# A change to a kernel

A Trainium2 kernel in raw Bass. Each change is traced through the code before it is run; then its result is given, and at the end why.

## The inputs

From the reference program:

~~~python
kernel_name = 'mk_seq_preln_d2_jaxref_r8_08bd29'
~~~

The reference program's inputs, by name, type and shape:

~~~text
L0_attn_x: float32 [4, 512, 128]
L0_attn_w_qkv: float32 [128, 384]
L0_attn_scale: float32 [16, 1, 1]
L0_attn_w_out: float32 [128, 128]
L0_attn_b_out: float32 [128]
L0_ffn_router_w: float32 [128, 16]
L0_ffn_router_b: float32 [16]
L0_ffn_w1: float32 [16, 128, 256]
L0_ffn_b1: float32 [16, 256]
L0_ffn_w2: float32 [16, 256, 128]
L0_ffn_b2: float32 [16, 128]
L1_attn_W_attn: float32 [3072, 128]
L1_attn_b_attn: float32 [3072]
L1_attn_W_proj: float32 [128, 1024]
L1_attn_b_proj: float32 [128]
L1_ffn_w_router: float32 [128, 8]
L1_ffn_w1: float32 [8, 128, 512]
L1_ffn_b1: float32 [8, 512]
L1_ffn_w2: float32 [8, 512, 128]
L1_ffn_b2: float32 [8, 128]
~~~

## The kernel

This version passes the check below. Parts that the changes do not touch are left out, as marked.

~~~python
import math
from contextlib import ExitStack
import numpy as np
import concourse.bass as bass
from concourse import mybir
F32 = mybir.dt.float32
F32R = mybir.dt.float32r
ALU = mybir.AluOpType
ACT = mybir.ActivationFunctionType
AX = mybir.AxisListType
P = 128
EPS = 1e-5
MASKED = 1e37
FLOOR = 1e36
TAKEN = -3e38
SENTINEL = 1e37
NCONST = 15
def apart(eng, passed):
    eng.sem_inc(passed, 1)
def need(eng, sem, value):
    if isinstance(value, int) and value <= 0:
        return
    eng.wait_ge(sem, value)
class Steps:
    def __init__(self, eng, sem, it, per, before=0, per_trip=None):
        self.eng, self.sem, self.per, self.n = eng, sem, per, 0
        self.ranked = {}
        self.base = it * (per if per_trip is None else per_trip) + before
    def inc(self, ins):
        ins.then_inc(self.sem, 1)
        self.n += 1
    def wait(self, n=None):
        self.eng.wait_ge(self.sem, self.base + (self.n if n is None else n))
    def close(self):
        assert self.n == self.per, (self.n, self.per)
def build(nc, a, out):
    B, N, C = a["x"].shape
    NT = N // P
    T = B * NT
    H = 16
    D1 = a["wv1"].shape[1] // H
    TOT = P * NT * (NT + 1) // 2
    OFF = [P * i * (i + 1) // 2 for i in range(NT)]
    SLOTS = H * NT
    E0, _, I0 = a["w1_0"].shape
    E1, _, I1 = a["w1_1"].shape
    with ExitStack() as ctx:
        def sb(name, shape, dt=F32):
            return ctx.enter_context(nc.sbuf_tensor(name, shape, dt))
        def sem(name):
            return ctx.enter_context(nc.semaphore(name))
# ... lines 52 to 68 left out
        rb0 = sb("rb0", [P, E0])
        rw1 = sb("rw1", [P, E1])
        b1t0 = sb("b1t0", [P, E0 * I0 // P])
        b1t1 = sb("b1t1", [P, E1 * I1 // P])
        b2s0 = sb("b2s0", [E0, C])
        b2s1 = sb("b2s1", [E1, C])
        banks = [ctx.enter_context(nc.psum_tensor(f"bank{i}", [P, 512], F32)) for i in range(8)]
        x_loaded = sem("x_loaded")
        const_loaded = sem("const_loaded")
        consts = sem("consts")
        passed = sem("passed")
        CONST_LOADS = [
            (scale_in, a["scale_rows"]), (bo0, a["b_out"].partition_broadcast(P)),
            (bo1, a["b_proj"].partition_broadcast(P)), (bv1, a["b_v"].partition_broadcast(P)),
            (bqk_in, a["b_qk"]), (rw0, a["router_w"]), (rb0, a["router_b"].partition_broadcast(P)),
            (rw1, a["w_router"]), (b1t0, a["b1_0"]), (b1t1, a["b1_1"]), (b2s0, a["b2_0"]),
            (b2s1, a["b2_1"]), (headrow, a["headrow"]),
        ]
        with nc.Block() as block:
            @block.sync
            def _(sp):
                xd = a["x"].rearrange("b (t p) c -> p (b t) c", p=P)
                for q in range(4):
                    sp.dma_start(x_tok[:, q * T // 4:(q + 1) * T // 4, :],
                                 xd[:, q * T // 4:(q + 1) * T // 4, :]).then_inc(x_loaded, 16)
            @block.scalar
            def _(act):
                for dst, src in CONST_LOADS:
                    act.dma_start(dst[:], src).then_inc(const_loaded, 16)
            @block.gpsimd
            def _(pool):
                c = Steps(pool, consts, 0, NCONST)
                for t, v in ((ident, 0.0), (strict, 1.0), (ones, 1.0), (notdiag, 1.0), (pen0, 0.0),
                             (rneg, -1.0), (causal, 0.0)):
                    c.inc(pool.memset(t[:], v))
                c.wait()
                last = slice(N - P, N)
                def select(t, cmp, fill, base, chan, step):
                    c.inc(pool.affine_select(out=t, in_=t, compare_op=cmp, fill=fill, base=base,
                                             pattern=[[step, P]], channel_multiplier=chan))
                select(ident[:], ALU.not_equal, 1.0, 0, 1, -1)
                select(strict[:], ALU.is_gt, 0.0, 0, -1, 1)
                select(notdiag[:], ALU.not_equal, 0.0, 0, 1, -1)
                select(pen0[:, last], ALU.is_gt, MASKED, 0, 1, -1)
                select(rneg[:, last], ALU.is_gt, 0.0, 0, 1, -1)
                select(causal[:, last], ALU.is_ge, -MASKED, 0, 1, -1)
                c.wait()
                pool.wait_ge(const_loaded, 16 * len(CONST_LOADS))
                c.inc(pool.tensor_scalar(scale0[:], scale_in[:], -1.0, None, ALU.mult))
                c.inc(pool.tensor_scalar(bqs[:], bqk_in[:, 0, :], -1.0 / math.sqrt(D1), None, ALU.mult))
                c.wait()
                c.close()
        def attention(layer):
            L1 = layer == 1
            with ExitStack() as at:
                def sbt(name, shape, dt=F32):
                    return at.enter_context(nc.sbuf_tensor(f"{name}{layer}", shape, dt))
                def s_(name):
                    return at.enter_context(nc.semaphore(f"{name}{layer}"))
                UNITS = H if L1 else 4
                PER = H // UNITS
                NCH = H * D1 // P if L1 else 1
                VW = D1 if L1 else 32
                AHEAD = 4
                NP = 8
                LOS = 2 if L1 else 4
                TURN = 8
                BIAS = 4
                EXP = 3
                LAG = 2
                PTB = 4
                OUTS = ((3, (0, 1)), (6, (2, 3))) if L1 else ((3, (0, 1, 2, 3)),)
                V_SLOTS = (18, 22, 26, 30, 42, 46, 50, 54) if L1 else (18, 42)
                XB_SLOT = 54 if L1 else 40
                NV = len(V_SLOTS)
                NO = len(OUTS)
                GROUP = 2 * NT if L1 else SLOTS
                OEV = SLOTS // GROUP
                SUMS = 2 * NT if L1 else PER * NT
                HG = GROUP // NT
                HR = P // HG
                R_T, R_Q, R_K, R_S, R_D, R_TOP, R_PEN, R_ADJ = 9, 10, 11, 12, 16, 20, 59, 60
                NB = 3 + 2 * NT if L1 else 1
                st = sbt("st", [P, T, 6])
                mv = sbt("mv", [P, T, 2])
                ve = sbt("ve", [P, T])
                sd = sbt("sd", [P, T])
                rs = sbt("rs", [P, T])
                xn = sbt("xn", [P, NT, C])
                wq = sbt("wq", [P, UNITS, P])
                wk = sbt("wk", [P, UNITS, P])
                wv = sbt("wv", [P, H * D1 if L1 else C])
                wo = sbt("wo", [P, NCH, C])
                xb_next = sbt("xb_next", [P, N])
                xb = sbt("xb", [P, N])
                q_full = sbt("q_full", [P, N])
                k_full = sbt("k_full", [P, N])
                q_hi = sbt("q_hi", [P, 2, N], F32R)
                q_lo = sbt("q_lo", [P, 2, N], F32R) if L1 else None
                k_st = sbt("k_st", [P, 2, N], F32R)
                q_head = None if L1 else sbt("q_head", [P, 2, N], F32R)
                v_st = sbt("v_st", [P, NT, H * VW])
                probs = sbt("probs", [P, NP, N])
                rowmin = sbt("rowmin", [P, NP])
                rsum = sbt("rsum", [P, 2 * SUMS])
                rinv = sbt("rinv", [P, NT, HG])
                rinv_wide = sbt("rinv_wide", [P, NT, P])
                rb = sbt("spread_inv", [P, N])
                pt = sbt("pt", [P, PTB, N])
                yt = sbt("yt", [P, NCH, N])
                if L1:
                    adj = sbt("adj", [P, TOT])
                    rq_full = sbt("rq_full", [P, N])
                    rk_full = sbt("rk_full", [P, N])
                    rq_hi = sbt("rq_hi", [P, N], F32R)
                    rq_lo = sbt("rq_lo", [P, N], F32R)
                    rk_st = sbt("rk_st", [P, N], F32R)
                    rl = sbt("relu", [P, NT, N])
                    w0 = sbt("w0", [P, NT, N + 8])
                    w1 = sbt("w1", [P, NT, N + 8])
                    top = sbt("top", [P, NT, 8])
                    KEEP = max(1, int(N * 0.2)) - 1
                    PAD = -KEEP % 8
                    ROUNDS = (KEEP + PAD) // 8
                s_bank = banks[0:2]
                t_bank = banks[2:4]
                turn_bank = banks[4]
                n_bank = banks[5]
                o_bank = banks[6:8] if L1 else [banks[6]]
                w_loaded = s_("w_loaded")
                preset = s_("preset")
                dve_step = s_("dve_step")
                var_ready = s_("var_ready")
                root_ready = s_("root_ready")
                xn_ready = s_("xn_ready")
                n_filled = s_("n_filled")
                n_read = s_("n_read")
                xb_ready = s_("xb_ready")
                v_proj = s_("v_proj")
                v_ready = s_("v_ready")
                q_proj = s_("q_proj")
                k_proj = s_("k_proj")
                q_copied = s_("q_copied")
                k_copied = s_("k_copied")
                q_rounded = s_("q_rounded")
                k_rounded = s_("k_rounded")
                lo_ready = s_("lo_ready")
                head_ready = s_("head_ready")
                scores = s_("scores")
# ... lines 218 to 235 left out
                def need(eng, sem, value):
                    if isinstance(value, int) and value <= 0:
                        return
                    eng.wait_ge(sem, value + (sem.name in from_one))
                def start(eng, sems):
                    for sem in sems:
                        eng.sem_inc(sem, 1)
                def unit_at(s):
                    h, i = divmod(s, NT)
                    if i or h % PER:
                        return None
                    return h // PER + (2 if L1 else 1)
                def outs_before(b, s):
                    return (b + s // SLOTS - 1) * NO + sum(o < s % SLOTS for o, _ in OUTS)
                def values_before(b, s):
                    n = (b + s // SLOTS) * NV + NV // 2 + sum(v < s % SLOTS for v in V_SLOTS)
                    return min(n, B * NV) if isinstance(n, int) else n
                def copied_by_dve(m):
                    return m % NT in () if L1 else m % NT == 3
                def pt_wait(eng, b, m):
                    h, i = divmod(m, NT)
                    per = sum(copied_by_dve(j) for j in range(NT))
                    by_dve = sum(copied_by_dve(j) for j in range(i + 1))
                    if copied_by_dve(m):
                        need(eng, pt_dve, (b * H + h) * per + by_dve)
                    else:
                        need(eng, pt_act, (b * H + h) * (NT - per) + i + 1 - by_dve)
                def turn_free(pe, b, s):
                    need(pe, x_ready, outs_before(b, s))
                    need(pe, v_ready, values_before(b, s))
                def pe_q(pe, b, u):
                    if not L1 or u % UNITS == 0:
                        need(pe, xb_ready, b + u // UNITS + 1)
                    need(pe, k_copied, b * UNITS + u)
                    pe.matmul(turn_bank[:], wq[:, u % UNITS, :], xb[:], start=True, stop=True).then_inc(q_proj, 1)
                def pe_k(pe, b, u):
                    need(pe, q_copied, b * UNITS + u + 1)
                    pe.matmul(turn_bank[:], wk[:, u % UNITS, :], xb[:], start=True, stop=True).then_inc(k_proj, 1)
                def pe_value(pe, n, j, units):
                    need(pe, k_copied, units)
# ... lines 276 to 291 left out
                def pe_out(pe, n, part):
                    _, tiles = OUTS[part]
                    need(pe, o_ready, (n + 1) * OEV)
                    need(pe, x_ready, n * NO + part)
                    if not (isinstance(n, int) and n == B - 1):
                        need(pe, k_copied, n * UNITS + unit_after(SLOTS + OUTS[part][0]))
                    for i in tiles:
                        for ch in range(NCH):
                            mm = pe.matmul(turn_bank[:, i * P:(i + 1) * P], yt[:, ch, i * P:(i + 1) * P],
                                           wo[:, ch, :], start=(ch == 0), stop=(ch == NCH - 1))
                    mm.then_inc(out_proj, 1)
                def pe_next_x(pe, n):
                    need(pe, xn_ready, n + 1)
                    need(pe, n_read, n * NB)
                    for i in range(NT):
                        mm = pe.transpose(n_bank[:, i * P:(i + 1) * P], xn[:, i, :], ident[:])
                    mm.then_inc(n_filled, 1)
                def pe_rank_unit(pe, n, k):
                    need(pe, n_read, n * NB + k)
                    w = wq if k == 1 else wk
                    pe.matmul(n_bank[:], w[:, 0, :], xb_next[:], start=True, stop=True).then_inc(n_filled, 1)
                def pe_rank_scores(pe, n, i):
                    need(pe, n_read, n * NB + 3 + i)
                    if i == 0:
                        need(pe, rank_lo, 2 * n + 2)
                    K, rows = P * (i + 1), slice(i * P, (i + 1) * P)
                    pe.matmul(n_bank[:, 0:K], rq_hi[:, rows], rk_st[:, 0:K], start=True, stop=False)
                    pe.matmul(n_bank[:, 0:K], rq_lo[:, rows], rk_st[:, 0:K], start=False, stop=True)\
                        .then_inc(n_filled, 1)
                def pe_decay(pe, n, i):
                    need(pe, n_read, n * NB + 3 + NT + i)
                    need(pe, relu_ready, n * NT + i + 1)
                    diag = slice(P * i, P * (i + 1))
                    mm = pe.matmul(n_bank[:, diag], strict[:], rl[:, i, diag], start=True, stop=True)
                    if i:
                        pe.matmul(n_bank[:, 0:P * i], strict[:], rl[:, i, 0:P * i], start=True, stop=False,
                                  skip_group_check=True)
                    for r in range(i):
                        mm = pe.matmul(n_bank[:, 0:P * (r + 1)], ones[:], rl[:, r, 0:P * (r + 1)],
                                       start=False, stop=(r == i - 1), skip_group_check=True)
                    mm.then_inc(n_filled, 1)
                def pe_score(pe, b, m):
                    h, i = divmod(m, NT)
                    u = h // PER
                    K = P * (i + 1)
                    dst = s_bank[m % 2][:, 0:K]
                    rows = slice(i * P, (i + 1) * P)
                    need(pe, biased, b * SLOTS + m - 1)
                    if i == 0:
                        need(pe, lo_ready, b * UNITS * LOS + LOS * (u + 1))
                    if L1:
                        pe.matmul(dst, q_hi[:, u % 2, rows], k_st[:, u % 2, 0:K], start=True, stop=False)
                        mm = pe.matmul(dst, q_lo[:, u % 2, rows], k_st[:, u % 2, 0:K], start=False, stop=True)
                    else:
                        if i == 0:
                            need(pe, head_ready, b * H + h + 1)
                        mm = pe.matmul(dst, q_head[:, h % 2, rows], k_st[:, u % 2, 0:K], start=True, stop=True)
                    mm.then_inc(scores, 1)
                def pe_transpose(pe, b, s):
                    need(pe, exped, b * SLOTS + s + 1)
                    pt_wait(pe, b, s - 2)
                    for kb in range(s % NT + 1):
                        mm = pe.transpose(t_bank[s % 2][:, kb * P:(kb + 1) * P],
                                          probs[:, s % NP, kb * P:(kb + 1) * P], ident[:])
                    mm.then_inc(transposed, 1)
                def pe_spread(pe, b, n):
                    need(pe, widened, b * OEV + n + 1)
                    need(pe, spread_copied, b * OEV + n)
                    need(pe, o_ready, b * OEV + n)
                    bank = o_bank[(n + 1) % 2] if L1 else banks[7]
                    for i in range(NT):
                        mm = pe.transpose(bank[:, i * P:(i + 1) * P], rinv_wide[:, i, :], ident[:])
                    mm.then_inc(spread, 1)
                def pe_pv(pe, b, s):
                    h, i = divmod(s % SLOTS, NT)
                    pt_wait(pe, b, s)
                    if s % SLOTS == 0:
                        need(pe, v_ready, (b + s // SLOTS) * NV + NV // 2)
                    if s % SLOTS == SLOTS // 2:
                        need(pe, v_ready, (b + 1) * NV)
                    if s % GROUP == 0:
                        need(pe, o_ready, b * OEV + s // GROUP - (1 if L1 else 0))
                        if L1:
                            need(pe, spread_copied, b * OEV + s // GROUP)
                    bank = o_bank[s // GROUP % 2] if L1 else o_bank[0]
                    row = (h % 2) * D1 if L1 else 32 * (h // 4)
                    for kb in range(i + 1):
                        first = kb == 0 and (L1 or (i == 0 and h % 4 == 0))
                        last = kb == i and (L1 or h % 4 == 3)
                        mm = pe.matmul(bank[row:row + VW, i * P:(i + 1) * P],
                                       v_st[:, kb, h * VW:(h + 1) * VW],
                                       pt[:, s % PTB, kb * P:(kb + 1) * P],
                                       start=first, stop=last, skip_group_check=True)
                    mm.then_inc(pv_done, 1)
                def pe_slots(pe, b, slots, last):
                    for s in slots:
                        if s < SLOTS and not last and s >= TURN:
                            if s == R_T:
                                pe_next_x(pe, b + 1)
                            if L1 and s == R_Q:
                                pe_rank_unit(pe, b + 1, 1)
                            if L1 and s == R_K:
                                pe_rank_unit(pe, b + 1, 2)
                            if L1 and R_S <= s < R_S + NT:
                                pe_rank_scores(pe, b + 1, s - R_S)
                            if L1 and R_D <= s < R_D + NT:
                                pe_decay(pe, b + 1, s - R_D)
                        for k, product in ((0, pe_q), (1, pe_k)):
                            u = unit_at(s - k)
                            if s >= k and u is not None and (u < UNITS or not last):
                                if k == 0:
                                    turn_free(pe, b, s)
                                product(pe, b, u)
                        if s in V_SLOTS:
                            j = V_SLOTS.index(s)
                            if j < NV // 2:
                                pe_value(pe, b, j + NV // 2, b * UNITS + min(unit_after(s), UNITS if last else 99))
                            elif not last:
                                pe_value(pe, b + 1, j - NV // 2, b * UNITS + unit_after(s))
                        for part, (o, _) in enumerate(OUTS):
                            if s == SLOTS + o:
                                pe_out(pe, b, part)
                        if s + AHEAD < SLOTS or not last:
                            pe_score(pe, b, s + AHEAD)
                        if 0 <= s and (s < SLOTS or not last):
                            pe_transpose(pe, b, s)
                        if s >= LAG and (s - LAG < SLOTS or not last):
                            pe_pv(pe, b, s - LAG)
                        if s >= 0 and s % GROUP == GROUP - 1 and (s < SLOTS or not last):
                            pe_spread(pe, b, s // GROUP)
                def unit_after(s):
                    h = s // NT
                    return h // PER + (2 if L1 else 1) + 1
                def pe_program(pe):
                    start(pe, (pv_done, spread, out_proj))
                    pe.wait_ge(w_loaded, 64)
                    pe_next_x(pe, 0)
                    if L1:
                        pe_rank_unit(pe, 0, 1)
                        pe_rank_unit(pe, 0, 2)
                        for i in range(NT):
                            pe_rank_scores(pe, 0, i)
                        for i in range(NT):
                            pe_decay(pe, 0, i)
                    for u in range(unit_at(0)):
                        pe_q(pe, 0, u)
                        pe_k(pe, 0, u)
                    for j in range(NV // 2):
                        pe_value(pe, 0, j, unit_at(0))
                    pe_slots(pe, 0, range(-AHEAD, TURN), False)
                    with pe.Fori(0, B - 1) as b:
                        pe_slots(pe, b, range(TURN, SLOTS + TURN), False)
                    pe_slots(pe, B - 1, range(TURN, SLOTS + TURN), True)
                def dve_stats(dve, c):
                    for t in range(T):
                        c.inc(dve.bn_stats(st[:, t, :], x_tok[:, t, :]))
                    c.wait()
                    for t in range(T):
                        c.inc(dve.bn_aggr(mv[:, t, :], st[:, t, :]))
                    c.wait()
                    dve.tensor_scalar(ve[:], mv[:, :, 1], EPS, None, ALU.add).then_inc(var_ready, 1)
                    dve.wait_ge(root_ready, 1)
                    c.inc(dve.reciprocal(rs[:], sd[:]))
                    c.wait()
                def dve_norm(dve, n):
                    need(dve, n_filled, (n - 1) * NB + 1)
                    for i in range(NT):
                        t = bass.ds(n * NT + i, 1)
                        ins = dve.tensor_scalar(xn[:, i, :], x_tok[:, t, :].rearrange("p a c -> p (a c)"),
                                                mv[:, t, 0:1].rearrange("p a c -> p (a c)"), rs[:, t],
                                                ALU.subtract, ALU.mult)
                    ins.then_inc(xn_ready, 1)
                def dve_relu(dve, c, n, i):
                    K = P * (i + 1)
                    need(dve, n_filled, n * NB + 4 + i)
                    dve.scalar_tensor_tensor(out=rl[:, i, 0:K], in0=n_bank[:, 0:K], scalar=0.0,
                                             in1=rneg[:, N - K:N], op0=ALU.min, op1=ALU.mult).then_inc(n_read, 1)
                    need(dve, n_read, n * NB + 4 + i)
                    dve.memset(rl[:, i, 0:1], 0.0).then_inc(relu_ready, 1)
                def dve_decay(dve, c, n, i):
                    K = P * (i + 1)
                    need(dve, n_filled, n * NB + 4 + NT + i)
                    dve.scalar_tensor_tensor(out=w0[:, i, 0:K], in0=n_bank[:, 0:K], scalar=-1.0,
                                             in1=causal[:, N - K:N], op0=ALU.mult, op1=ALU.add).then_inc(n_read, 1)
                RANKING = [(r, i, take) for r in range(ROUNDS) for take in (False, True)
                           for i in range(NT)] if L1 else []
                def dve_rank(dve, c, k):
                    r, i, take = RANKING[k]
                    src = w0 if r == 0 else w1
                    W = P * (i + 1) + PAD
                    if r or take:
                        c.wait(c.ranked[i])
                        apart(dve, passed)
                    if take:
                        c.inc(dve.match_replace(out=w1[:, i, 0:W], in_to_replace=top[:, i, :],
                                                in_values=src[:, i, 0:W], imm_value=TAKEN))
                    else:
                        c.inc(dve.max(top[:, i, :], src[:, i, 0:W]))
                    c.ranked[i] = c.n
                def dve_penalty(dve, c):
                    c.wait()
                    for i in range(NT):
                        K = P * (i + 1)
                        c.inc(dve.tensor_scalar(w1[:, i, 0:K], w1[:, i, 0:K], TAKEN / 2, MASKED, ALU.is_gt, ALU.mult))
                    c.wait()
                    for i in range(NT):
                        blk = w1[:, i, P * i:P * (i + 1)]
                        c.inc(dve.tensor_tensor(blk, blk, notdiag[:], ALU.mult))
                def dve_adj(dve, c, n):
                    need(dve, biased, n * SLOTS)
                    apart(dve, passed)
                    c.wait()
                    for i in range(NT):
                        K = P * (i + 1)
                        c.inc(dve.tensor_tensor(adj[:, OFF[i]:OFF[i] + K], w1[:, i, 0:K], w0[:, i, 0:K], ALU.subtract))
                    c.wait()
                RANK_STEPS = ROUNDS * 2 * NT + 3 * NT if L1 else 0
# ... lines 509 to 523 left out
                def dve_round(dve, b, u):
                    need(dve, q_copied, b * UNITS + u + 1)
                    need(dve, scores, b * SLOTS + (u - 1) * PER * NT)
                    dve.tensor_copy(q_hi[:, u % 2, :], q_full[:]).then_inc(q_rounded, 1)
                def dve_head(dve, b, h):
                    need(dve, lo_ready, (b * UNITS + h // PER + 1) * LOS)
                    need(dve, scores, b * SLOTS + (h - 1) * NT)
                    dve.tensor_scalar(q_head[:, h % 2, :], q_hi[:, h // PER % 2, :].bitcast(F32),
                                      headrow[:, h % PER:h % PER + 1], None, ALU.mult).then_inc(head_ready, 1)
                def dve_bias(dve, b, m):
                    K = P * (m % NT + 1)
                    k = m % NP
                    need(dve, scores, b * SLOTS + m + 1)
                    need(dve, transposed, b * SLOTS + m - NP + 1)
                    apart(dve, passed)
                    bias = adj[:, OFF[m % NT]:OFF[m % NT] + K] if L1 else pen0[:, N - K:N]
                    dve.tensor_tensor_reduce(probs[:, k, 0:K], s_bank[m % 2][:, 0:K], bias, 1.0, FLOOR,
                                             ALU.add, ALU.min, rowmin[:, k:k + 1]).then_inc(biased, 1)
                def dve_copy(dve, b, s):
                    K = P * (s % NT + 1)
                    need(dve, transposed, b * SLOTS + s + 1)
                    need(dve, pv_done, b * SLOTS + s + 1 - PTB)
                    dve.tensor_copy(pt[:, s % PTB, 0:K], t_bank[s % 2][:, 0:K]).then_inc(pt_dve, 1)
                def dve_invert(dve, c, b, g):
# ... lines 548 to 552 left out
                    else:
                        need(dve, spread, b * OEV)
                        c.inc(dve.tensor_scalar(src, src, 0.5, None, ALU.max))
                        c.wait()
                        dst = rinv[:, :, g * PER:(g + 1) * PER]
                    dve.reciprocal(dst, src.rearrange("p (h i) -> p i h", i=NT)).then_inc(inverted, 1)
                    if (g + 1) * SUMS % GROUP == 0:
                        need(dve, inverted, b * (SLOTS // SUMS) + g + 1)
                        dve.tensor_copy(rinv_wide[:].rearrange("p i (h r) -> p i h r", r=HR),
                                        rinv[:].unsqueeze(3).to_broadcast([P, NT, HG, HR])).then_inc(widened, 1)
                def dve_outputs(dve, b, n):
                    need(dve, pv_done, b * SLOTS + (n + 1) * GROUP)
                    need(dve, spread_copied, b * OEV + n + 1)
                    need(dve, out_proj, b * NO)
                    dve.tensor_tensor(yt[:, n, :], o_bank[n % len(o_bank)][:], rb[:], ALU.mult).then_inc(o_ready, 1)
                def dve_add(dve, c, n, part):
                    _, tiles = OUTS[part]
                    need(dve, out_proj, n * NO + part + 1)
                    k = len(tiles)
                    xs = x_tok[:, bass.ds(n * NT + tiles[0], k), :]
                    o = turn_bank[:, tiles[0] * P:(tiles[-1] + 1) * P].rearrange("p (t c) -> p t c", c=C)
                    c.inc(dve.tensor_tensor(xs, xs, o, ALU.add))
                    c.wait()
                    bo = bo1 if L1 else bo0
                    dve.tensor_tensor(xs, xs, bo[:].unsqueeze(1).to_broadcast([P, k, C]), ALU.add).then_inc(x_ready, 1)
                def dve_slots(dve, c, b, slots, last):
                    for s in slots:
                        for part, (o, _) in enumerate(OUTS):
                            if s == SLOTS + o + 1:
                                dve_add(dve, c, b, part)
                        if not last and L1 and s == R_ADJ:
                            dve_adj(dve, c, b + 1)
                        if s + BIAS >= 0 and (s + BIAS < SLOTS or not last):
                            dve_bias(dve, b, s + BIAS)
                        if s == TURN and not last:
                            dve_norm(dve, b + 1)
                        u = unit_at(s - 1)
                        if s >= 1 and u is not None and (u < UNITS or not last):
                            dve_round(dve, b, u)
                        if not L1 and s >= 0 and s % NT == 1 and (s // NT + 2 < H or not last):
                            dve_head(dve, b, s // NT + 2)
                        if s >= 0 and copied_by_dve(s) and (s < SLOTS or not last):
                            dve_copy(dve, b, s)
                        if s >= GROUP and s % GROUP == LAG:
                            dve_outputs(dve, b, s // GROUP - 1)
                        if s - 1 in V_SLOTS:
                            j = V_SLOTS.index(s - 1)
                            if j < NV // 2:
                                dve_value(dve, b, j + NV // 2)
                            elif not last:
                                dve_value(dve, b + 1, j - NV // 2)
                        if 0 <= s < SLOTS and s % SUMS == SUMS - 2:
                            dve_invert(dve, c, b, s // SUMS)
                        if s >= SLOTS and s % SUMS == SUMS - 2 and not last:
                            dve_invert(dve, c, b + 1, s % SLOTS // SUMS)
                        if not last and L1 and s >= TURN:
                            if R_S <= s < R_S + NT:
                                dve_relu(dve, c, b + 1, s - R_S)
                            if R_D <= s < R_D + NT:
                                dve_decay(dve, c, b + 1, s - R_D)
                            if s == R_TOP:
                                need(dve, n_read, (b + 2) * NB)
                                apart(dve, passed)
                            for k in range(len(RANKING)):
                                if s == R_TOP + k * (R_PEN - R_TOP) // len(RANKING):
                                    dve_rank(dve, c, k)
                            if s == R_PEN:
                                dve_penalty(dve, c)
                def dve_program(dve):
                    start(dve, (x_ready, o_ready, inverted))
                    if L1:
                        for i in range(NT):
                            K = P * (i + 1)
# ... lines 626 to 635 left out
                    if L1:
                        for i in range(NT):
                            dve_relu(dve, c, 0, i)
                        for i in range(NT):
                            dve_decay(dve, c, 0, i)
                    for u in range(unit_at(0)):
                        dve_round(dve, 0, u)
                    if not L1:
                        dve_head(dve, 0, 0)
                        dve_head(dve, 0, 1)
                    for j in range(NV // 2):
                        dve_value(dve, 0, j)
                    if L1:
# ... lines 649 to 653 left out
                        dve_adj(dve, c, 0)
                    dve_slots(dve, c, 0, range(-AHEAD, TURN), False)
                    c.close()
                    tail = NO + (0 if L1 else SLOTS // SUMS)
# ... lines 658 to 663 left out
                    c = Steps(dve, dve_step, B - 1, tail, head, per)
                    dve_slots(dve, c, B - 1, slots, True)
                    c.close()
                def act_next_x(act, n):
                    need(act, n_filled, n * NB + 1)
                    need(act, v_proj, n * NV - NV // 2)
                    need(act, xb_ready, n)
                    act.activation(xb_next[:], n_bank[:], ACT.Copy).then_inc(n_read, 1)
                def act_rank_q(act, n):
                    need(act, n_filled, n * NB + 2)
                    act.activation(rq_full[:], n_bank[:], ACT.Identity, bias=bqs[:, 0:1],
                                   scale=-1.0 / math.sqrt(D1)).then_inc(n_read, 1)
                    need(act, n_read, n * NB + 2)
                    act.activation(rq_hi[:], rq_full[:], ACT.Copy).then_inc(rank_q, 1)
                def act_rank_k(act, n):
                    need(act, n_filled, n * NB + 3)
                    act.activation(rk_full[:], n_bank[:], ACT.Identity, bias=bqk_in[:, 1, 0:1]).then_inc(n_read, 1)
                    need(act, n_read, n * NB + 3)
                    act.activation(rk_st[:], rk_full[:], ACT.Copy).then_inc(rank_k, 1)
                def act_q(act, b, u):
                    g = b * UNITS + u
                    need(act, q_proj, g + 1)
                    need(act, lo_ready, g * LOS)
                    if L1:
                        act.activation(q_full[:], turn_bank[:], ACT.Identity, bias=bqs[:, u % UNITS:u % UNITS + 1],
                                       scale=-1.0 / math.sqrt(D1)).then_inc(q_copied, 1)
                    else:
                        act.activation(q_full[:], turn_bank[:], ACT.Copy,
                                       scale=scale0[:, u % UNITS:u % UNITS + 1]).then_inc(q_copied, 1)
                def act_k(act, b, u):
                    g = b * UNITS + u
                    need(act, k_proj, g + 1)
                    if L1:
                        act.activation(k_full[:], turn_bank[:], ACT.Identity,
                                       bias=bqk_in[:, 1, u % UNITS:u % UNITS + 1]).then_inc(k_copied, 1)
                    else:
                        act.activation(k_full[:], turn_bank[:], ACT.Copy).then_inc(k_copied, 1)
                    need(act, k_copied, g + 1)
                    need(act, scores, b * SLOTS + (u - 1) * PER * NT)
                    act.activation(k_st[:, u % 2, :], k_full[:], ACT.Copy).then_inc(k_rounded, 1)
                def act_exp(act, b, m):
                    K = P * (m % NT + 1)
                    k, r = m % NP, m % (2 * SUMS)
                    need(act, biased, b * SLOTS + m + 1)
                    if m % SUMS == 0:
                        need(act, inverted, b * (SLOTS // SUMS) + m // SUMS - 1)
                    act.activation(probs[:, k, 0:K], probs[:, k, 0:K], ACT.Exp, bias=rowmin[:, k:k + 1],
                                   scale=-1.0, accum_out=rsum[:, r:r + 1]).then_inc(exped, 1)
                def act_copy(act, b, s):
                    K = P * (s % NT + 1)
                    need(act, transposed, b * SLOTS + s + 1)
                    need(act, pv_done, b * SLOTS + s + 1 - PTB)
                    act.activation(pt[:, s % PTB, 0:K], t_bank[s % 2][:, 0:K], ACT.Copy).then_inc(pt_act, 1)
                def act_spread(act, b, n):
                    need(act, spread, b * OEV + n + 1)
                    need(act, o_ready, b * OEV + n)
                    bank = o_bank[(n + 1) % 2] if L1 else banks[7]
                    act.activation(rb[:], bank[:], ACT.Copy).then_inc(spread_copied, 1)
                def act_slots(act, b, slots, last):
                    for s in slots:
                        if not last and s >= TURN:
                            if s == R_T:
                                act_next_x(act, b + 1)
                            if L1 and s == R_Q:
                                act_rank_q(act, b + 1)
                            if L1 and s == R_K:
                                act_rank_k(act, b + 1)
                        if s + EXP >= 0 and (s + EXP < SLOTS or not last):
                            act_exp(act, b, s + EXP)
                        if s >= 0 and not copied_by_dve(s) and (s < SLOTS or not last):
                            act_copy(act, b, s)
                        for k, step in ((0, act_q), (1, act_k)):
                            u = unit_at(s - k)
                            if s >= k and u is not None and (u < UNITS or not last):
                                step(act, b, u)
                        if s >= 0 and s % GROUP == GROUP - 1 and (s < SLOTS or not last):
                            act_spread(act, b, s // GROUP)
                def act_program(act):
                    start(act, (spread_copied,))
                    need(act, var_ready, 1)
                    act.activation(sd[:], ve[:], ACT.Sqrt).then_inc(root_ready, 1)
                    act_next_x(act, 0)
                    if L1:
                        act_rank_q(act, 0)
                        act_rank_k(act, 0)
                    for u in range(unit_at(0)):
                        act_q(act, 0, u)
                        act_k(act, 0, u)
                    act_slots(act, 0, range(-AHEAD, TURN), False)
                    with act.Fori(0, B - 1) as b:
                        act_slots(act, b, range(TURN, SLOTS + TURN), False)
                    act_slots(act, B - 1, range(TURN, SLOTS + TURN), True)
                def pool_xb(pool, n):
                    need(pool, n_read, n * NB + 1)
                    need(pool, k_proj, n * UNITS)
                    need(pool, v_proj, n * NV)
                    apart(pool, passed)
                    pool.tensor_copy(xb[:], xb_next[:]).then_inc(xb_ready, 1)
                    need(pool, xb_ready, n + 1)
                def pool_rank_lo(pool, n):
                    need(pool, rank_q, n + 1)
                    pool.tensor_tensor(rq_lo[:], rq_full[:], rq_hi[:].bitcast(F32), ALU.subtract).then_inc(rank_lo, 1)
                    need(pool, rank_lo, 2 * n + 1)
                    need(pool, rank_k, n + 1)
                    pool.tensor_tensor(rk_st[64:P, :], rk_full[64:P, :], rk_st[64:P, :].bitcast(F32),
                                       ALU.subtract).then_inc(rank_lo, 1)
                    need(pool, rank_lo, 2 * n + 2)
                def pool_unit(pool, b, u):
                    lo = (b * UNITS + u) * LOS
                    k = u % 2
                    need(pool, q_rounded, b * UNITS + u + 1)
                    if L1:
                        pool.tensor_tensor(q_lo[:, k, :], q_full[:], q_hi[:, k, :].bitcast(F32),
                                           ALU.subtract).then_inc(lo_ready, 1)
                    else:
                        pool.tensor_tensor(q_hi[64:P, k, :], q_full[64:P, :], q_hi[64:P, k, :].bitcast(F32),
                                           ALU.subtract).then_inc(lo_ready, 1)
                    need(pool, k_rounded, b * UNITS + u + 1)
                    for n, rows in enumerate([slice(64, P)] if L1 else [slice(32, 64), slice(96, P)]):
                        need(pool, lo_ready, lo + n + 1)
                        pool.tensor_tensor(k_st[rows, k, :], k_full[rows, :], k_st[rows, k, :].bitcast(F32),
                                           ALU.subtract).then_inc(lo_ready, 1 + n)
                    need(pool, lo_ready, lo + LOS)
                def pool_slots(pool, b, slots, last):
                    for s in slots:
                        if not last and s >= TURN:
                            if L1 and s == R_K:
                                pool_rank_lo(pool, b + 1)
                            if s == XB_SLOT:
                                pool_xb(pool, b + 1)
                        u = unit_at(s)
                        if s >= 0 and u is not None and (u < UNITS or not last):
                            pool_unit(pool, b, u)
                def pool_program(pool):
                    pool_xb(pool, 0)
                    if L1:
                        pool_rank_lo(pool, 0)
                    for u in range(unit_at(0)):
                        pool_unit(pool, 0, u)
                    pool_slots(pool, 0, range(0, TURN), False)
                    with pool.Fori(0, B - 1) as b:
                        pool_slots(pool, b, range(TURN, SLOTS + TURN), False)
                    pool_slots(pool, B - 1, range(TURN, SLOTS + TURN), True)
                with nc.Block() as block:
                    @block.sync
                    def _(sp):
                        for dst, name in ((wq, "wq"), (wk, "wk"), (wv, "wv"), (wo, "wo")):
                            sp.dma_start(dst[:], a[f"{name}{layer}"]).then_inc(w_loaded, 16)
                        sp.wait_ge(w_loaded, 64)
                    @block.tensor
                    def _(pe):
                        pe_program(pe)
                    @block.vector
                    def _(dve):
                        dve_program(dve)
                    @block.scalar
                    def _(act):
                        act_program(act)
                    @block.gpsimd
                    def _(pool):
                        pool_program(pool)
        def experts(layer):
            E, I, TOPK = (E0, I0, 4) if layer == 0 else (E1, I1, 1)
# ... lines 827 to 830 left out
            NF = I // P
            PADW = 8 - TOPK
            RW = E + PADW
            CH = T * P // 512
            TC = T // CH
            w1d, w2d = a[f"w1_{layer}"], a[f"w2_{layer}"]
            with ExitStack() as at:
                def sbt(name, shape, dt=F32):
                    return at.enter_context(nc.sbuf_tensor(f"m{layer}_{name}", shape, dt))
                def s_(name):
                    return at.enter_context(nc.semaphore(f"m{layer}_{name}"))
# ... lines 842 to 894 left out
                def act_rounds(f):
                    return f % 2 == 0
                ROUND_D = sum(not act_rounds(f) for f in range(NF))
# ... lines 898 to 911 left out
                def pe_second(pe, e, u, k):
                    n = e * CH + k
                    need(pe, lo_ready, (n + 1) * NF)
                    need(pe, acc, n - 1)
                    for i in range(TC):
                        dst = o_bank[k % 2][:, i * P:(i + 1) * P]
                        rows = slice(i * P, (i + 1) * P)
                        for f in range(NF):
                            pe.matmul(dst, hid_hi[:, k % 2, f, rows], w2_hi[:, u, f, :], start=(f == 0), stop=False)
                            pe.matmul(dst, hid_hi[:, k % 2, f, rows], w2_lo[:, u, f, :], start=False, stop=False)
                            mm = pe.matmul(dst, hid_lo[:, k % 2, f, rows], w2_hi[:, u, f, :], start=False, stop=(f == NF - 1))
                    mm.then_inc(expert_out, 1)
                def pe_pair(pe, t, last):
                    for u in range(2):
                        e = t * 2 + u
                        for k in range(CH):
                            if k < CH - 1:
                                pe_first(pe, e, u, k + 1)
                            elif u == 0:
                                pe_first(pe, e + 1, 1, 0)
                            elif not last:
                                pe_first(pe, e + 1, 0, 0)
                            pe_second(pe, e, u, k)
# ... lines 935 to 988 left out
                def dve_acc(dve, e, u, k):
                    n = e * CH + k
                    need(dve, expert_out, n + 1)
                    if not isinstance(n, int) or n >= CH:
                        need(dve, acc, n - CH + 1)
                    for i in range(TC):
                        tile = TC * k + i
                        ins = dve.scalar_tensor_tensor(
                            out=x_tok[:, tile, :], in0=o_bank[k % 2][:, i * P:(i + 1) * P],
                            scalar=comb[:, tile, bass.ds(e, 1)], in1=x_tok[:, tile, :],
                            op0=ALU.mult, op1=ALU.add)
                    ins.then_inc(acc, 1)
                def dve_pair(dve, t, last):
                    for u in range(2):
                        e = t * 2 + u
                        for k in range(CH):
                            if k < CH - 1:
                                dve_low(dve, e, u, k + 1)
                            elif u == 0:
                                dve_low(dve, e + 1, 1, 0)
                            elif not last:
                                dve_low(dve, e + 1, 0, 0)
                            dve_acc(dve, e, u, k)
                def dve_program(dve):
# ... lines 1013 to 1018 left out
                    c.wait()
                    c.inc(dve.tensor_scalar(ve[:], mv[:, :, 1], EPS, None, ALU.add))
                    c.wait()
                    dve.sem_inc(var_ready, 1)
# ... lines 1023 to 1068 left out
                    step.wait()
                    step.inc(dve.tensor_scalar(pk[:, :, 0:E], pk[:, :, 0:E], 0.0, None, ALU.is_lt))
                    step.wait()
                    step.inc(dve.tensor_tensor(comb[:], pr[:, :, 0:E], pk[:, :, 0:E], ALU.mult))
# ... lines 1073 to 1115 left out
                def act_pair(act, t):
                    for u in range(2):
                        for k in range(CH):
                            act_hidden(act, t * 2 + u, u, k)
                def act_program(act):
                    act.wait_ge(var_ready, 1)
                    act.activation(sd[:], ve[:], ACT.Sqrt).then_inc(root_ready, 1)
                    for q in range(CH):
                        act.wait_ge(xnt_ready, q + 1)
                        act.activation(xt[:, q * 512:(q + 1) * 512], banks[6 + q % 2][:], ACT.Copy).then_inc(xt_ready, 1)
                    act.wait_ge(shifted, 1)
                    act.activation(pr[:, :, 0:E], lg[:], ACT.Exp).then_inc(router_exp, 1)
                    act_pair(act, 0)
                    with act.Fori(1, E // 2) as t:
                        act_pair(act, t)
                def pool_split(pool, e, u, t):
                    need(pool, weights[u], 32 * (t + 1))
                    need(pool, expert_out, (e - 1) * CH)
                    n = e * 4
                    for step, (hi, lo, raw) in enumerate(((w1_hi[:, u, :], w1_lo[:, u, :], w1s[:, u, :]),
                                                          (w2_hi[:, u], w2_lo[:, u], w2s[:, u]))):
                        apart(pool, passed)
                        pool.tensor_copy(hi, raw).then_inc(w_split, 1)
                        need(pool, w_split, n + 2 * step + 1)
                        pool.tensor_tensor(lo, raw, hi.bitcast(F32), ALU.subtract).then_inc(w_split, 1)
                        need(pool, w_split, n + 2 * step + 2)
                with nc.Block() as block:
                    @block.sync
                    def _(sp):
                        for u in range(2):
                            sp.dma_start(w1s[:, u, :], w1d[u]).then_inc(weights[u], 16)
                            sp.dma_start(w2s[:, u, :, :], w2d[u].rearrange("(f p) c -> p f c", p=P)).then_inc(weights[u], 16)
                        with sp.Fori(0, E // 2 - 1) as t:
                            for u in range(2):
                                sp.wait_ge(w_split, (t * 2 + u + 1) * 4)
                                e = bass.ds(t * 2 + 2 + u, 1)
                                sp.dma_start(w1s[:, u, :], w1d[e].rearrange("e p i -> p (e i)")).then_inc(weights[u], 16)
                                sp.dma_start(w2s[:, u, :, :], w2d[e].rearrange("e (f p) c -> p (e f) c", p=P)).then_inc(weights[u], 16)
                    @block.tensor
                    def _(pe):
                        pe_program(pe)
                    @block.vector
                    def _(dve):
                        dve_program(dve)
                    @block.scalar
                    def _(act):
                        act_program(act)
                    @block.gpsimd
                    def _(pool):
                        for u in range(2):
                            pool_split(pool, u, u, 0)
                        with pool.Fori(1, E // 2) as t:
                            for u in range(2):
                                pool_split(pool, t * 2 + u, u, t)
# ... lines 1170 to 1176 left out
            def _(sp):
                sp.dma_start(out.rearrange("b (t p) c -> p (b t) c", p=P), x_tok[:]).then_inc(stored, 16)
                sp.wait_ge(stored, 16)
def kernel(**inputs):
# ... lines 1181 to 1184 left out
    C = x.shape[-1]
    H = i["L0_attn_scale"].shape[0]
    d0 = C // H
    D1 = i["L1_attn_W_attn"].shape[0] // 3 // H
    def four(w):
        return np.repeat(w.reshape(C, 4, 1, 4 * d0), 4, axis=2).reshape(C, 4, 128)
    def two(w):
        return np.repeat(w.T.reshape(C, H, 1, D1), 2, axis=2).reshape(C, H, 2 * D1)
    wqkv = i["L0_attn_w_qkv"]
    wa, ba = i["L1_attn_W_attn"], i["L1_attn_b_attn"]
    M = H * D1
# ... lines 1196 to 1199 left out
    arrays = {
# ... lines 1201 to 1203 left out
        "scale_rows": np.tile(np.repeat(scale.T, d0, axis=0), (4, 1)),
# ... lines 1205 to 1211 left out
    for n in (0, 1):
        E, _, F = i[f"L{n}_ffn_w1"].shape
# ... lines 1214 to 1219 left out
    aps = {k[3:]: nc.dram_tensor(k, v.shape, mybir.dt.from_np(v.dtype), kind="ExternalInput").ap()
           for k, v in arrays.items()}
    out = nc.dram_tensor("out_x", x.shape, mybir.dt.from_np(x.dtype), kind="ExternalOutput").ap()
# ... lines 1223 to 1226 left out
~~~

## The check

Each version is built for the chip and then run in the instruction-level simulator with its race detector on. The run must end, and the outputs must be finite and agree with the reference within bounds. A version can fail by a data race, a semaphore race, a deadlock, NaN or inf, wrong values, a read of memory that it has not written, or a refusal by the build. The simulator fills memory that was never written with NaN and refuses most reads of bytes that still belong to an earlier tile.

## Change 1, to the kernel above

~~~diff
--- before.py
+++ after.py
@@ -133,8 +133,8 @@
                 NP = 8
                 LOS = 2 if L1 else 4
                 TURN = 8
-                BIAS = 4
-                EXP = 3
+                BIAS = 3
+                EXP = 2
                 LAG = 2
                 PTB = 4
                 OUTS = ((3, (0, 1)), (6, (2, 3))) if L1 else ((3, (0, 1, 2, 3)),)
@@ -147,7 +147,8 @@
                 SUMS = 2 * NT if L1 else PER * NT
                 HG = GROUP // NT
                 HR = P // HG
-                R_T, R_Q, R_K, R_S, R_D, R_TOP, R_PEN, R_ADJ = 9, 10, 11, 12, 16, 20, 59, 60
+                R_T, R_Q, R_K, R_S, R_D, R_TOP, R_PEN = 9, 10, 11, 12, 16, 20, 59
+                R_ADJ = SLOTS - BIAS
                 NB = 3 + 2 * NT if L1 else 1
                 st = sbt("st", [P, T, 6])
                 mv = sbt("mv", [P, T, 2])
@@ -396,6 +397,14 @@
                                 pe_rank_scores(pe, b + 1, s - R_S)
                             if L1 and R_D <= s < R_D + NT:
                                 pe_decay(pe, b + 1, s - R_D)
+                        if s + AHEAD < SLOTS or not last:
+                            pe_score(pe, b, s + AHEAD)
+                        if 0 <= s and (s < SLOTS or not last):
+                            pe_transpose(pe, b, s)
+                        if s >= LAG and (s - LAG < SLOTS or not last):
+                            pe_pv(pe, b, s - LAG)
+                        if s >= 0 and s % GROUP == GROUP - 1 and (s < SLOTS or not last):
+                            pe_spread(pe, b, s // GROUP)
                         for k, product in ((0, pe_q), (1, pe_k)):
                             u = unit_at(s - k)
                             if s >= k and u is not None and (u < UNITS or not last):
@@ -411,14 +420,6 @@
                         for part, (o, _) in enumerate(OUTS):
                             if s == SLOTS + o:
                                 pe_out(pe, b, part)
-                        if s + AHEAD < SLOTS or not last:
-                            pe_score(pe, b, s + AHEAD)
-                        if 0 <= s and (s < SLOTS or not last):
-                            pe_transpose(pe, b, s)
-                        if s >= LAG and (s - LAG < SLOTS or not last):
-                            pe_pv(pe, b, s - LAG)
-                        if s >= 0 and s % GROUP == GROUP - 1 and (s < SLOTS or not last):
-                            pe_spread(pe, b, s // GROUP)
                 def unit_after(s):
                     h = s // NT
                     return h // PER + (2 if L1 else 1) + 1
@@ -728,14 +729,14 @@
                                 act_rank_q(act, b + 1)
                             if L1 and s == R_K:
                                 act_rank_k(act, b + 1)
+                        for k, step in ((1, act_q), (2, act_k)):
+                            u = unit_at(s - k)
+                            if s >= k and u is not None and (u < UNITS or not last):
+                                step(act, b, u)
                         if s + EXP >= 0 and (s + EXP < SLOTS or not last):
                             act_exp(act, b, s + EXP)
                         if s >= 0 and not copied_by_dve(s) and (s < SLOTS or not last):
                             act_copy(act, b, s)
-                        for k, step in ((0, act_q), (1, act_k)):
-                            u = unit_at(s - k)
-                            if s >= k and u is not None and (u < UNITS or not last):
-                                step(act, b, u)
                         if s >= 0 and s % GROUP == GROUP - 1 and (s < SLOTS or not last):
                             act_spread(act, b, s // GROUP)
                 def act_program(act):
~~~

### Trace

1. Hunks in order.
 - `BIAS` 4→3, `EXP` 4-slot lead 3→2: slot of `dve_bias` (s_bank, probs, rowmin, adj, `biased`) and of `act_exp` (probs, rsum, `exped`).
 - `R_ADJ` 60→`SLOTS - BIAS` = 61: slot of `dve_adj` (adj, w0, w1).
 - PE: score, transpose, pv and spread move ahead of pe_q/pe_k, pe_value and pe_out within a slot (turn_bank, s_bank, t_bank, o_bank).
 - ACT: act_q moves to unit_at(s-1), act_k to unit_at(s-2), both ahead of exp and copy (q_full, k_full, k_st, `q_copied`, `k_copied`, `k_rounded`).

2. BIAS. The first DVE slots are -4 (m=-1, skipped) and -3 (m=0). The prologue ends at slot 7 with m=10. The loop runs m=11..74, and the next trip starts at 64+11=75, so nothing is skipped. The last trip stops at m=63, slot 60. bias(m) at slot m-3 waits `scores` m+1, issued in PE slot m-4. `pe_score` m waits `biased` m-1, supplied by bias(m-2) at DVE slot m-5. No cycle. probs reuse is closed by `need(dve, transposed, b * SLOTS + m - NP + 1)`.

3. EXP. exp(m) at ACT slot m-2 waits bias(m) at DVE slot m-3; transpose(m) needs it in PE slot m. Does exp come late for the inverse? For L1, invert g=7 is at DVE slot 62; exp(63) is at ACT slot 61 and depends on bias(63) at DVE slot 60. For L0, invert at 14 needs exp(15) at ACT slot 13. The order holds. The head of dve_invert is left out. rsum reuse is closed by `m // SUMS - 1` on `inverted`: exp(16) in L1 waits invert(0) of slot 6.

4. dve_adj. It waits `need(dve, biased, n * SLOTS)` with n=b+1, i.e. 64(b+1). bias(63) issues at slot 60, and at slot 61 dve_adj precedes bias(64). At slot 60 the count would fall one short; 61 fits. Penalty at 59 precedes it, and `c.wait()` covers w1. No c.inc user moves across it: dve_add is at 68 and 71. It stays inside the loop, so the Steps totals do not change. bias(64) reads the new adj after the closing `c.wait()`.

5. ACT unit coverage. L1 units start at slots 0,4,...,68: act_q at 1,5,...,69, act_k at 2,6,...,70. The boundaries 7|8 and 71|next 8 cut no unit. The L0 starts at 0,16,32,48,64 fare likewise. On the last trip `u < UNITS` is tested on all engines with the same u.

6. Does PE's pe_k stall before something ACT needs? L1 unit 6: pe_q slot 16, act_q slot 17, pe_k slot 17. Before act_q, ACT needs transpose(16), issued in PE slot 16, and exp(18), whose bias is at DVE slot 15. act_k is first at ACT slot 18, and pe_value at PE slot 18 asks `k_copied` for unit_after(18)=7, which is units 0..6: met. At slot 22 it asks 8, and unit 7's act_k is at 22: met.

7. Slots 9 to 12, L1. ACT slot 9 runs act_next_x before act_q(4). PE slot 9 issues pe_next_x first and waits `q_copied` in pe_k only afterwards. ACT 10: rank_q waits pe_rank_unit at PE slot 10, which needs only act_next_x; then act_k(4). Pool finishes unit 4, then rank_lo, before PE slot 12 needs `rank_lo`. No cycle.

8. Operand readiness. score(24), unit 6, is in PE slot 20 and needs Pool's unit 6, fed by act_q and dve_round at 17 and act_k at 18. The tightest start, score(8) in slot 4, needs unit 2: slots 0 to 2. L0 head 8 at DVE slot 25 needs unit 2 of slots 16 to 18. All come earlier.

9. Overwrites. q_full: act_q waits `lo_ready` g*LOS. k_full has no wait of its own; act_k(u) follows act_q(u) on ACT's strict FIFO queue, and act_q had waited for Pool to finish unit u-1. k_st: `scores` (u-1)*PER*NT. turn_bank: pe_q waits `k_copied` and turn_free; pe_k waits `q_copied`.

10. Tail. L1 PE slot 66 pv(64) waits `o_ready` 7 and `spread_copied` 8, from slots 58 and 63. L0 pv(64) waits outputs at DVE slot 66, which need pv(63) from PE slot 65; bias(69) ahead of them needs score 69, also PE slot 65. pe_out at 67 needs L1 `k_copied` 19 (act_k slot 66); at 70 it needs 20 (act_k slot 70, first). pe_q(68) waits dve_add at DVE slot 68, fed by PE slot 67. No cycle.

11. Spread moved ahead of products: PE slot 63 waits widened from DVE slot 62, which needs no later PE work. o_bank is guarded by `o_ready` b*OEV+n, and the following pv by `spread_copied`.

12. Every moved access keeps an explicit wait, and each wait is met from an earlier position. The riskiest is the k_full overwrite by the later act_k, closed by `need(act, lo_ready, g * LOS)` ahead of it on ACT. Left-out parts (dve_value, pe_value, dve_invert) are untouched by the diff. The forecast is a pass.

Verdict before the run: it passes the check (chance of passing: 92 in 100).

### Result

The version passed the check.

## Why change 1 passed

A near version deadlocked:

~~~text
DeadlockException: Deadlock detected!
simulate(): machine quiescent with 12 timeline(s) still parked — deadlock:
  Core 0: DVE waits for an instruction of its own.
  The program has branches, so an instruction said to be still to come may never run.
  Core 0: DVE is stuck at I-10358 (EventSemaphore, just before kernel.py:506): biased1 (Sem187) is 63 and must be >= 64. DVE I-16311 (ISA, kernel.py:540) adds 1 on each pass of its loop, and DVE is stuck in that loop at I-10358; 116 more instructions would add to it.
[cut]
~~~

From that version to this one (the hunks that bear on the fault; 3 others are left out):

~~~diff
--- before.py
+++ after.py
@@ -148,5 +148,6 @@
                 HG = GROUP // NT
                 HR = P // HG
-                R_T, R_Q, R_K, R_S, R_D, R_TOP, R_PEN, R_ADJ = 9, 10, 11, 12, 16, 20, 59, 60
+                R_T, R_Q, R_K, R_S, R_D, R_TOP, R_PEN = 9, 10, 11, 12, 16, 20, 59
+                R_ADJ = SLOTS - BIAS
                 NB = 3 + 2 * NT if L1 else 1
                 st = sbt("st", [P, T, 6])
~~~

The change lowers `BIAS` to 3, so the loop issues bias m in DVE slot m-3 and bias 63 in slot 60. `dve_adj` for the next batch waits `need(dve, biased, n * SLOTS)`, which is 64 on the first loop trip (n=1). In `dve_slots` the call to `dve_adj` stands before `dve_bias` within a slot.

With `R_ADJ` at 60 the wait comes when only m=0..62 have counted, and the missing increment is behind it on the same queue. The near run shows exactly that: "DVE waits for an instruction of its own", `biased1` "is 63 and must be >= 64".

`R_ADJ = SLOTS - BIAS` gives 61, so bias 63 is already issued. Bias 64, the first to read the new `adj`, still comes after `dve_adj` and its closing `c.wait()`. In the starting kernel `BIAS` was 4: bias 63 fell in slot 59, so 60 was right.

The rule comes from the code: a wait must follow, on its own queue, the increments it needs from its own engine. The message confirms it. The ACT and PE moves also differ from the near version, but the named semaphore is incremented only by `dve_bias`, and its stuck wait depends on `R_ADJ`.

On a chip. No chip run of this version is shown, and a pass in the simulator leaves that open.

The trace in hindsight. The forecast was right. Step 4 decided it: "At slot 60 the count would fall one short; 61 fits" is the near version's fault, and the message's 63 against 64 agrees.

Step 1 is false in "`EXP` 4-slot lead 3→2": the lead was 3 slots and becomes 2. The slots and counts in steps 2 to 11 recount correctly.

Step 12 names the `k_full` overwrite as riskiest. The order of `act_q` and `act_k` for one unit did not change, and the sharper risk was step 4's wait.

The pass settles the cycle doubts of steps 6, 7, 10 and 11 for the simulated run. Step 3 on inversion rests partly on left-out lines of `dve_invert`, and steps 6 and 9 on those of `pe_value`.

To carry over. When a software-pipeline lead such as `BIAS` changes, recompute every fixed slot whose wait counts that stage's increments. Check, including the order inside a slot, that the last needed increment precedes the wait on the same engine and that the first reader of the new data follows.
